# Graph attention over a dense adjacency, with residual add and layer norm

A Trainium2 kernel in raw Bass, and a series of changes to it. Each change is traced through the code, then its result is given.

The setup phase projects `x` on PE, finds maxima and exponentials, and splits the weighted features into three bf16 parts in `G` and two fp16 parts in `F`, working through four `wide` buffers of which two lie inside the `step` memory. The main phase runs 16 groups of 512 output rows, each over 16 quads of 512 neighbours. For each quad SP loads adjacency, Pool clamps it to bytes in `edge`, PE transposes it, and ACT, DVE and Pool fill one of four `step` slots with the sign of the score. DVE masks that slot with the edges in `take_step`, forms the complement in `take_rest`, and PE adds both against `G` and `F` into six PSUM banks. Counting semaphores order every hand-over, some starting at `LEAD` = 4, and `finish` normalizes a group while the next one runs.

## The reference

~~~python
import numpy as np
import jax
import jax.numpy as jnp
def _softmax(x, axis=-1):
    return jax.nn.softmax(x, axis=axis)
def _gelu(x):
    return jax.nn.gelu(x, approximate=True)
def _silu(x):
    return jax.nn.silu(x)
def _sigmoid(x):
    return jax.nn.sigmoid(x)
def _layernorm(x, axis=-1, eps=1e-05):
    m = jnp.mean(x, axis=axis, keepdims=True)
    v = jnp.var(x, axis=axis, keepdims=True)
    return (x - m) / jnp.sqrt(v + eps)
def _scatter_add(tgt, idx, src, axis=0):
    return tgt.at[idx].add(src)
def _segment_sum(src, seg, n):
    return jax.ops.segment_sum(src, seg, n)
kernel_name = 'mk_adj_resnorm_d1_adj_r2_20b569'
def setup_inputs(seed: int=0):
    np.random.seed(seed)
    _w = jnp.asarray
    def _rec_inputs():
        import jax
        import jax.numpy as jnp
        _gk = jax.random.key(seed)
        x = 0.0002141 + 1 * jax.random.normal(jax.random.fold_in(_gk, 1), (8192, 128), jnp.float32)
        _a = jax.random.bernoulli(jax.random.fold_in(_gk, 2), 0.000976562, (8192, 8192))
        _a = jnp.logical_or(_a, jnp.swapaxes(_a, -1, -2))
        _a = jnp.logical_or(_a, jnp.eye(8192, dtype=bool))
        adj = _a.astype(jnp.int32)
        return (x, adj)
    x, adj = _rec_inputs()
    def _L0_gnn_setup():
        import jax, jax.numpy as jnp
        import numpy as np
        N, IN_DIM, OUT_DIM, K = (3072, 128, 32, 4)
        NEG_SLOPE = 0.2
        key = jax.random.key(seed)
        k1, k2, k3, k4 = jax.random.split(key, 4)
        h = jax.random.normal(k1, (N, IN_DIM), dtype=jnp.float32)
        adj = jax.random.randint(k2, (N, N), 0, 2, dtype=jnp.int32)
        W = jax.random.normal(k3, (OUT_DIM * K, IN_DIM), dtype=jnp.float32) * (1.414 / np.sqrt(IN_DIM))
        a = jax.random.normal(k4, (K, 2 * OUT_DIM), dtype=jnp.float32) * (1.414 / np.sqrt(OUT_DIM))
        return {'h': h, 'adj': adj, 'W': W, 'a': a}
    _L0_gnn_all = _L0_gnn_setup()
    _L0_gnn_in = {k: v for k, v in _L0_gnn_all.items() if k in ('W', 'a')}
    del _L0_gnn_all
    return {'x': x, 'adj': adj, 'L0_gnn_W': _L0_gnn_in['W'], 'L0_gnn_a': _L0_gnn_in['a']}
def reference(x, adj, L0_gnn_W, L0_gnn_a):
    import jax
    import jax.numpy as jnp
    def _L0_gnn_ref(h, adj, W, a):
        import jax, jax.numpy as jnp
        import numpy as np
        N, IN_DIM, OUT_DIM, K = (3072, 128, 32, 4)
        NEG_SLOPE = 0.2
        n = h.shape[0]
        Wh = (h @ W.T).reshape(n, K, OUT_DIM).transpose(1, 0, 2)
        a1 = a[:, :OUT_DIM]
        a2 = a[:, OUT_DIM:]
        score_src = jnp.einsum('knd,kd->kn', Wh, a1)[:, :, None]
        score_dst = jnp.einsum('knd,kd->kn', Wh, a2)[:, None, :]
        e = jax.nn.leaky_relu(score_src + score_dst, NEG_SLOPE)
        e = jnp.where((adj == 0)[None, :, :], -jnp.inf, e)
        alpha = jax.nn.softmax(e, axis=-1)
        alpha = jnp.nan_to_num(alpha, nan=0.0)
        h_prime = jnp.einsum('kij,kjd->kid', alpha, Wh)
        return h_prime.transpose(1, 0, 2).reshape(n, K * OUT_DIM)
    x = _layernorm(x + _L0_gnn_ref(x, adj, L0_gnn_W, L0_gnn_a), axis=-1)
    return x
_drawn_inputs = setup_inputs
def setup_inputs(seed=0):
    import zlib
    import numpy as np
    out = dict(_drawn_inputs(seed))
    spreads = {}
    factors = {}
    for name, (base, spread) in spreads.items():
        noise = np.random.default_rng([zlib.crc32(name.encode()), seed]).standard_normal(out[name].shape)
        drawn = base * np.exp(spread * noise) if base else spread * noise
        out[name] = jnp.asarray(drawn.astype(out[name].dtype))
    for name, factor in factors.items():
        out[name] = (out[name] * factor).astype(out[name].dtype)
    return out
~~~

## The kernel

This version passes the check below.

~~~python
from contextlib import ExitStack
import concourse.bass as bass
from concourse import mybir
def gat_layernorm(nc, x, adj, W, a, out):
    fp32, bf16, fp16, i32 = mybir.dt.float32, mybir.dt.bfloat16, mybir.dt.float16, mybir.dt.int32
    u8, i8, fp8 = mybir.dt.uint8, mybir.dt.int8, mybir.dt.float8e4
    ALU = mybir.AluOpType
    ACT = mybir.ActivationFunctionType
    AX = mybir.AxisListType
    P = 128
    N, D_IN = x.shape
    HEADS, D_OUT = a.shape[0], a.shape[1] // 2
    D_ALL = HEADS * D_OUT
    SLOPE, EPS = 0.2, 1e-5
    STEEP = 2.0 ** 40
    EXPONENT_BITS = 0x7F800000
    TINY = 1e-37
    ONES = 0x01010101
    U, E = 2, 2
    IB = U * E
    ROWS = IB * P
    GROUPS = N // ROWS
    QUADS = N // ROWS
    JB = N // P
    TJ = 4
    NW = 4
    XT = N // ROWS
    NA = 4
    N8 = 2
    NS = 4
    NL = 2
    WORDS = ROWS * IB // 4
    HC = D_OUT + 1
    BP, FP = 3, 2
    BC, FC = BP * HC, FP * HC
    CH = BC + FC
    CHUNKS = IB * HEADS
    PER_BANK = 512 // CH
    BANKS = -(-CHUNKS // PER_BANK)
    USED = PER_BANK * CH
    PC = D_ALL + 2 * HEADS
    DVE_TILES = [(n, 3) for n in range(IB)]
    POOL_TILES = [(3, 2), (3, 1)]
    ACT_TILES = [(n, h) for n in range(IB) for h in range(HEADS) if (n, h) not in DVE_TILES + POOL_TILES]
    ctx = ExitStack()
    with ctx:
        def sb(name, shape, dt):
            return ctx.enter_context(nc.sbuf_tensor(name, shape, dt))
        def sem(name):
            return ctx.enter_context(nc.semaphore(name))
        G_words = sb("G", [P, JB, HEADS * BC], bf16)
        G = G_words[:, :, :].rearrange("p j (h s c) -> p j h s c", h=HEADS, s=BP)
        F = sb("F", [P, JB, HEADS, FP, HC], fp16)
        s_all = sb("s_all", [P, 2, HEADS, ROWS], fp32)
        adj_t = sb("adj_t", [P, NA, IB, ROWS], i32)
        edge = sb("edge", [P, N8, IB, ROWS], i8)
        step = sb("step", [P, NS, HEADS, WORDS], i32)
        rest = sb("rest", [P, NL, HEADS, WORDS], i32)
        xr = sb("xr", [P, 2, IB, D_IN], fp32)
        res, y = xr[:, 0], xr[:, 1]
        edge16 = edge[:, :, :, :].bitcast(bf16)
        step_u8, step_f8, rest_f8 = (
            t[:, :, :, :].bitcast(dt).rearrange("p n h (u i e) -> p n h u i e", u=U, e=E)
            for t, dt in ((step, u8), (step, fp8), (rest, fp8)))
        S_words = step[:, :, :, :].rearrange("p n h w -> p (n h w)").bitcast(fp32)
        w_sb, identf, proj = S_words[:, 0:D_IN], S_words[:, D_IN:D_IN + P], S_words[:, D_IN + P:D_IN + P + PC]
        a_blk = sb("a_blk", [P, 2 * HEADS], fp32)
        identb = sb("identb", [P, P], bf16)
        zeros = sb("zeros", [P, 2], bf16)
        s_row = S_words[0:HEADS, D_IN + P + PC:D_IN + P + PC + 2 * ROWS].rearrange("p (n r) -> p n r", n=2)
        sd = sb("sd", [P, JB, 2 * HEADS], fp32)
        d_steep, d_neg = sd[:, :, 0:HEADS], sd[:, :, HEADS:2 * HEADS]
        Bv, Fv = (s_all[:, 1, h, 0:JB * HEADS].rearrange("p (j h) -> p j h", h=HEADS) for h in range(2))
        alpha = sb("alpha", [P, JB, HEADS], fp32)
        beta = sb("beta", [P, JB, HEADS], fp32)
        d_part = sb("d_part", [P, HEADS], fp32)
        d_max = sb("d_max", [P, HEADS], fp32)
        wh_part = sb("wh_part", [P, 2 * XT], fp32)
        wh_big = sb("wh_big", [P, 2], fp32)
        sigma = sb("sigma", [P, 2], fp32)
        late = sb("late", [P, CHUNKS * CH], fp32)
        WIDE = TJ * HEADS * 2 * HC
        in_S = D_IN + P + PC + 2 * ROWS
        wide = [part.rearrange("p (t h k c) -> p t h k c", t=TJ, h=HEADS, k=2)
                for start, words in ((0, late), (in_S, S_words))
                for part in (words[:, start + n * WIDE:start + (n + 1) * WIDE] for n in range(NW // 2))]
        xT = late[:, 0:2 * ROWS].rearrange("p (n r) -> p n r", n=2)
        acc_sb = late[:, :].rearrange("p (k c) -> p k c", c=CH)
        rden = sb("rden", [P, IB, HEADS], fp32)
        stats = sb("stats", [P, IB, 6], fp32)
        mv = sb("mv", [P, IB, 2], fp32)
        rstd = sb("rstd", [P, IB], fp32)
        eps_t = sb("eps_t", [P, 1], fp32)
        half_t = sb("half_t", [P, IB], fp32)
        Wh = G_words[:, :, :].bitcast(fp32)[:, :, 0:D_ALL]
        bank = [ctx.enter_context(nc.psum_tensor(f"bank{n}", [P, 512], fp32)) for n in range(8)]
        acc, tr, sp = bank[0:BANKS], bank[BANKS:8], bank[BANKS - 2:BANKS]
        edgeT16 = [t[:, :].bitcast(bf16).rearrange("p (u i) -> p u i", u=U) for t in tr]
        edgeT = [t[:, :].bitcast(i32).unsqueeze(1).to_broadcast([P, HEADS, WORDS]) for t in tr]
        sT = nc.dram_tensor("sT_scratch", [HEADS, N], fp32, kind="Internal").ap()
        x_v = x.rearrange("(t u p e) f -> t p u e f", u=U, p=P, e=E)
        o_v = out.rearrange("(t u p e) f -> t p u e f", u=U, p=P, e=E)
        adj_v = adj.rearrange("(g u p e) (q n) -> g q p u e n", u=U, p=P, e=E, n=ROWS)
        sT_v = sT.rearrange("h (t n) -> t h n", n=ROWS)
        def blocks(t):
            return t.rearrange("p (u e) f -> p u e f", u=U)
        consts_set = sem("consts_set")
        w_loaded = sem("w_loaded")
        x_loaded = [sem(f"x_loaded{n}") for n in range(2)]
        xT_psum = sem("xT_psum")
        xT_copied = sem("xT_copied")
        wT_psum = sem("wT_psum")
        proj_set = sem("proj_set")
        wh_psum = sem("wh_psum")
        wh_copied = sem("wh_copied")
        s_copied = sem("s_copied")
        s_stored = sem("s_stored")
        s_loaded = [sem(f"s_loaded{n}") for n in range(2)]
        d_part_set = sem("d_part_set")
        d_max_set = sem("d_max_set")
        args_set = sem("args_set")
        exps_set = sem("exps_set")
        wide_set = sem("wide_set")
        part_set = sem("part_set")
        f_set = sem("f_set")
        rest1_set = sem("rest1_set")
        rest2_set = sem("rest2_set")
        adj_loaded = [sem(f"adj_loaded{n}") for n in range(NA)]
        edge_set = sem("edge_set")
        transposed = sem("transposed")
        act_compared = sem("act_compared")
        dve_compared = sem("dve_compared")
        pool_compared = sem("pool_compared")
        step_set = sem("step_set")
        step_taken = sem("step_taken")
        rest_set = sem("rest_set")
        rest_done = sem("rest_done")
        acc_done = sem("acc_done")
        acc_dve = sem("acc_dve")
        acc_act = sem("acc_act")
        res_loaded = sem("res_loaded")
        var_set = sem("var_set")
        rstd_set = sem("rstd_set")
        y_set = sem("y_set")
        stored = sem("stored")
        dve_chain = sem("dve_chain")
        def chunks_of(b):
            return min(PER_BANK, CHUNKS - b * PER_BANK)
        def quad_no(g, q):
            return g * QUADS + q
        def at(eng, n):
            return n if isinstance(n, int) else eng.snap(n)
        block = ctx.enter_context(nc.Block())
        LEAD = 4
        def done(n):
            return n + LEAD
        @block.sync
        def _(sync):
            sync.sem_inc(stored, 16 * LEAD)
            sync.sem_inc(s_stored, 16 * LEAD)
            sync.dma_start(w_sb, W[:, :]).then_inc(w_loaded, 16)
            sync.wait_ge(consts_set, 1)
            for h in range(HEADS):
                for side in range(2):
                    sync.dma_start(a_blk[h * D_OUT:(h + 1) * D_OUT, side * HEADS + h:side * HEADS + h + 1],
                                   a[h:h + 1, side * D_OUT:(side + 1) * D_OUT].rearrange("o n -> n o")
                                   ).then_inc(w_loaded, 16)
            def x_tile(t, n, waits):
                if waits:
                    sync.wait_ge(xT_psum, t - 1)
                sync.dma_start(blocks(xr[:, n]), x_v[t]).then_inc(x_loaded[n], 16)
            def s_store(t, n):
                sync.wait_ge(s_copied, done(t + 1))
                sync.dma_start(sT_v[t], s_row[:, n]).then_inc(s_stored, 16)
            x_tile(0, 0, False)
            x_tile(1, 1, False)
            with sync.Fori(0, XT // 2 - 1) as u:
                t = 2 * u
                for n in range(2):
                    x_tile(t + n + 2, n, True)
                    s_store(t + n, n)
            for n in range(2):
                s_store(XT - 2 + n, n)
            sync.wait_ge(s_stored, 16 * done(XT))
            def load_s(g, n):
                src = sT_v[g].unsqueeze(0).to_broadcast([P, HEADS, ROWS])
                sync.dma_start(s_all[:, n], src).then_inc(s_loaded[n], 16)
            def load_adj(g, q):
                sync.wait_ge(edge_set, done(at(sync, quad_no(g, q) - NA + 1)))
                for u in range(U):
                    sync.dma_start(adj_t[:, q % NA, u * E:(u + 1) * E], adj_v[g, q, :, u]).then_inc(adj_loaded[q % NA], 16)
            CLOSED = 13
            def group(g, n, first=False, last=False):
                for q in range(QUADS):
                    load_adj(g, q)
                    if q == CLOSED:
                        if first:
                            sync.wait_ge(part_set, done(3 * (JB // TJ)))
                        else:
                            sync.wait_ge(y_set, done(g))
                            sync.dma_start(o_v[g - 1], blocks(y)).then_inc(stored, 16)
                        if not last:
                            load_s(g + 1, 1 - n)
                        sync.dma_start(blocks(res), x_v[g]).then_inc(res_loaded, 16)
            load_s(0, 0)
            group(0, 0, first=True)
            with sync.Fori(0, GROUPS // 2 - 1) as u:
                g = 2 * u + 1
                group(g, 1)
                group(g + 1, 0)
            group(GROUPS - 1, 1, last=True)
            sync.wait_ge(y_set, done(GROUPS))
            sync.dma_start(o_v[GROUPS - 1], blocks(y)).then_inc(stored, 16)
            sync.wait_ge(stored, 16 * done(GROUPS))
        @block.gpsimd
        def _(pool):
            pool.sem_inc(edge_set, LEAD)
            nc.gpsimd.memset(a_blk[:, :], 0.0)
            nc.gpsimd.memset(zeros[:, :], 0.0)
            nc.gpsimd.memset(eps_t[:, :], EPS)
            nc.gpsimd.memset(half_t[:, :], -0.5)
            nc.gpsimd.memset(identb[:, :], 0.0)
            nc.gpsimd.memset(identf, 0.0).then_inc(consts_set, 1)
            pool.wait_ge(consts_set, 1)
            nc.gpsimd.affine_select(out=identb[:, :], in_=identb[:, :], compare_op=ALU.not_equal, fill=1.0,
                                    base=0, pattern=[[-1, P]], channel_multiplier=1).then_inc(consts_set, 1)
            nc.gpsimd.affine_select(out=identf, in_=identf, compare_op=ALU.not_equal, fill=1.0,
                                    base=0, pattern=[[-1, P]], channel_multiplier=1).then_inc(consts_set, 1)
            pool.wait_ge(d_part_set, 1)
            nc.gpsimd.partition_all_reduce(d_max[:, :], d_part[:, :], P, bass.bass_isa.ReduceOp.max).then_inc(d_max_set, 1)
            pool.wait_ge(d_part_set, 2)
            nc.gpsimd.partition_all_reduce(wh_big[:, 1:2], wh_big[:, 0:1], P, bass.bass_isa.ReduceOp.max).then_inc(d_max_set, 1)
            with pool.Fori(0, JB // TJ // NW) as u:
                m = NW * u
                for n in range(NW):
                    pool.wait_ge(part_set, done(3 * m + NW + n + 1))
                    nc.gpsimd.tensor_tensor(wide[n][:, :, :, 0], wide[n][:, :, :, 0], G[:, bass.ds((m + n) * TJ, TJ), :, 1, :],
                                            ALU.subtract).then_inc(rest2_set, 1)
            def take_edges(k):
                pool.wait_ge(adj_loaded[k % NA], 16 * U * (k // NA + 1))
                if k >= N8:
                    pool.wait_ge(transposed, k - N8 + 1)
                nc.gpsimd.tensor_scalar(edge[:, k % N8], adj_t[:, k % NA], 1.0, -1.0, ALU.min, ALU.max).then_inc(edge_set, 1)
            def inverse_deviation(g):
                pool.wait_ge(var_set, g + 1)
                nc.gpsimd.tensor_tensor(rstd[:, :], mv[:, :, 1], half_t[:, :], ALU.pow).then_inc(rstd_set, 1)
            for k in range(N8):
                take_edges(k)
            if POOL_TILES:
                pool.wait_ge(part_set, done(3 * (JB // TJ)))
                pool.wait_ge(f_set, JB // TJ)
            for g in range(GROUPS):
                if POOL_TILES:
                    pool.wait_ge(s_loaded[g % 2], 16 * (g // 2 + 1))
                for q in range(QUADS):
                    k = quad_no(g, q)
                    if POOL_TILES:
                        if k >= NS:
                            pool.wait_ge(rest_done, k - NS + 1)
                        for n, h in POOL_TILES:
                            last = nc.gpsimd.tensor_scalar(step_u8[:, k % NS, h, n // E, :, n % E], s_all[:, g % 2, h],
                                                           d_neg[:, q * IB + n, h:h + 1], None, ALU.is_ge)
                        last.then_inc(pool_compared, 1)
                    if k + N8 < GROUPS * QUADS:
                        if DVE_TILES:
                            pool.wait_ge(dve_compared, k + 1)
                        take_edges(k + N8)
                    if q == 9 and g > 0:
                        inverse_deviation(g - 1)
            inverse_deviation(GROUPS - 1)
        @block.scalar
        def _(act):
            for ready in (part_set, xT_copied, s_copied, acc_act):
                act.sem_inc(ready, LEAD)
            act.wait_ge(wT_psum, 1)
            nc.scalar.copy(proj, sp[0][:, 0:PC]).then_inc(proj_set, 1)
            with act.Fori(0, XT // 2) as u:
                t = 2 * u
                for n in range(2):
                    act.wait_ge(xT_psum, t + n + 1)
                    if n == 0:
                        act.wait_ge(wh_psum, done(t))
                    nc.scalar.copy(xT[:, n], tr[n][:, :]).then_inc(xT_copied, 1)
                for n in range(2):
                    act.wait_ge(wh_psum, done(t + n + 1))
                    act.wait_ge(s_stored, 16 * done(t))
                    nc.scalar.copy(s_row[:, n], sp[n][0:HEADS, :]).then_inc(s_copied, 1)
            act.wait_ge(args_set, 1)
            nc.scalar.activation(Bv[:, :, :], Bv[:, :, :], ACT.Exp)
            nc.scalar.activation(Fv[:, :, :], Fv[:, :, :], ACT.Exp, scale=SLOPE)
            nc.scalar.activation(alpha[:, :, :], alpha[:, :, :], ACT.Exp)
            nc.scalar.activation(beta[:, :, :], beta[:, :, :], ACT.Exp).then_inc(exps_set, 1)
            with act.Fori(0, JB // TJ // NW) as u:
                m = NW * u
                for part, ready in ((0, wide_set), (1, rest1_set), (2, rest2_set)):
                    for n in range(NW):
                        act.wait_ge(ready, m + n + 1)
                        blk = bass.ds((m + n) * TJ, TJ)
                        last = nc.scalar.copy(G[:, blk, :, part, :], wide[n][:, :, :, 0])
                        if part == 0:
                            last = nc.scalar.activation(F[:, blk, :, 0, :], wide[n][:, :, :, 1], ACT.Copy,
                                                        scale=sigma[:, 0:1])
                        last.then_inc(part_set, 1)
            act.wait_ge(part_set, done(3 * (JB // TJ)))
            act.wait_ge(f_set, JB // TJ)
            def take_sums(g):
                act.wait_ge(acc_done, g + 1)
                act.wait_ge(y_set, done(g))
                for b in range(BANKS // 2, BANKS):
                    n_ch = chunks_of(b)
                    nc.scalar.copy(late[:, b * USED:b * USED + n_ch * CH], acc[b][:, 0:n_ch * CH]).then_inc(acc_act, 1)
            def group(g, n, first=False):
                act.wait_ge(s_loaded[n], 8 * (g + 2 - n))
                for q in range(QUADS):
                    if not first or q >= NS:
                        act.wait_ge(rest_done, at(act, quad_no(g, q) - NS + 1))
                    for b, h in ACT_TILES:
                        last = nc.scalar.activation(step_u8[:, q % NS, h, b // E, :, b % E], s_all[:, n, h], ACT.Sigmoid,
                                                    scale=STEEP, bias=d_steep[:, q * IB + b, h:h + 1])
                    last.then_inc(act_compared, 1)
                    if q == 1 and not first:
                        take_sums(g - 1)
            group(0, 0, first=True)
            with act.Fori(0, GROUPS // 2 - 1) as u:
                g = 2 * u + 1
                group(g, 1)
                group(g + 1, 0)
            group(GROUPS - 1, 1)
            take_sums(GROUPS - 1)
        @block.vector
        def _(dve):
            links = [0]
            def link(ins):
                links[0] += 1
                ins.then_inc(dve_chain, 1)
                return links[0]
            for ready in (wh_copied, acc_dve, y_set):
                dve.sem_inc(ready, LEAD)
            with dve.Fori(0, XT // 2) as u:
                t = 2 * u
                for n in range(2):
                    dve.wait_ge(wh_psum, done(t + n + 1))
                    for half in range(2):
                        src = acc[2 * n + half][:, 0:2 * PC].rearrange("p (b c) -> p b c", b=2)
                        blk = bass.ds((t + n) * IB + 2 * half, 2)
                        nc.vector.tensor_copy(Wh[:, blk, :], src[:, :, 0:D_ALL])
                        nc.vector.tensor_reduce(wh_part[:, bass.ds(2 * (t + n) + half, 1)], src[:, :, 0:D_ALL], AX.XY,
                                                ALU.max, apply_absolute_value=True)
                        nc.vector.tensor_copy(sd[:, blk, :], src[:, :, D_ALL:PC]).then_inc(wh_copied, 1)
            dve.wait_ge(wh_copied, done(2 * XT))
            s_c, d_c = sd[:, :, 0:HEADS], sd[:, :, HEADS:2 * HEADS]
            nc.vector.tensor_reduce(d_part[:, :], d_c.rearrange("p j h -> p h j"), AX.X, ALU.max).then_inc(d_part_set, 1)
            dve.wait_ge(dve_chain, link(nc.vector.tensor_reduce(wh_big[:, 0:1], wh_part[:, :], AX.X, ALU.max)))
            nc.vector.tensor_scalar(wh_big[:, 0:1], wh_big[:, 0:1], 1.0, None, ALU.max).then_inc(d_part_set, 1)
            dve.wait_ge(d_max_set, 1)
            D_b = d_max[:, :].unsqueeze(1).to_broadcast([P, JB, HEADS])
            nc.vector.tensor_tensor(Bv[:, :, :], d_c, D_b, ALU.subtract)
            nc.vector.tensor_tensor(Fv[:, :, :], d_c, D_b, ALU.subtract)
            dve.wait_ge(dve_chain, link(nc.vector.tensor_tensor(alpha[:, :, :], s_c, D_b, ALU.add)))
            dve.wait_ge(dve_chain, link(nc.vector.scalar_tensor_tensor(
                beta[:, :, :], alpha[:, :, :], SLOPE, alpha[:, :, :], ALU.mult, ALU.max)))
            zs = late[:, 0:JB * HEADS].rearrange("p (j h) -> p j h", h=HEADS)
            dve.wait_ge(dve_chain, link(nc.vector.tensor_tensor(zs, alpha[:, :, :], beta[:, :, :], ALU.subtract)))
            dve.wait_ge(dve_chain, link(nc.vector.scalar_tensor_tensor(
                beta[:, :, :], alpha[:, :, :], SLOPE, beta[:, :, :], ALU.mult, ALU.subtract)))
            dve.wait_ge(dve_chain, link(nc.vector.tensor_scalar(d_steep, d_neg, STEEP, None, ALU.mult)))
            nc.vector.tensor_scalar(d_neg, d_neg, -1.0, None, ALU.mult)
            nc.vector.tensor_copy(alpha[:, :, :], zs).then_inc(args_set, 1)
            dve.wait_ge(d_max_set, 2)
            dve.wait_ge(dve_chain, link(nc.vector.tensor_scalar(
                sigma[:, 0:1].bitcast(i32), wh_big[:, 1:2].bitcast(i32), EXPONENT_BITS, None, ALU.bitwise_and)))
            dve.wait_ge(dve_chain, link(nc.vector.tensor_scalar(sigma[:, 1:2], sigma[:, 0:1], 2.0 ** -14, None, ALU.mult)))
            dve.wait_ge(dve_chain, link(nc.vector.reciprocal(sigma[:, 0:1], sigma[:, 1:2])))
            dve.wait_ge(exps_set, 1)
            nc.vector.tensor_scalar(beta[:, :, :], beta[:, :, :], sigma[:, 1:2], None, ALU.mult)
            def weigh(m, n):
                blk = bass.ds((m + n) * TJ, TJ)
                wh = Wh[:, blk, :].rearrange("p j (h c) -> p j h c", h=HEADS)
                for k, v in enumerate((Bv, Fv)):
                    vb = v[:, blk, :]
                    nc.vector.tensor_copy(wide[n][:, :, :, k, D_OUT], vb)
                    last = nc.vector.tensor_tensor(wide[n][:, :, :, k, 0:D_OUT], wh,
                                                   vb.unsqueeze(3).to_broadcast([P, TJ, HEADS, D_OUT]), ALU.mult)
                last.then_inc(wide_set, 1)
            dve.wait_ge(args_set, 1)
            with dve.Fori(0, JB // TJ // NW) as u:
                m = NW * u
                for n in range(NW):
                    dve.wait_ge(part_set, done(3 * m - NW + n + 1))
                    weigh(m, n)
                for n in range(NW):
                    dve.wait_ge(part_set, done(3 * m + n + 1))
                    blk = bass.ds((m + n) * TJ, TJ)
                    for t in range(TJ):
                        last = nc.vector.scalar_tensor_tensor(
                            F[:, (m + n) * TJ + t, :, 1, :], wide[n][:, t, :, 1], sigma[:, 0:1],
                            F[:, (m + n) * TJ + t, :, 0, :], ALU.mult, ALU.subtract)
                    last.then_inc(f_set, 1)
                    nc.vector.tensor_tensor(wide[n][:, :, :, 0], wide[n][:, :, :, 0], G[:, blk, :, 0, :],
                                            ALU.subtract).then_inc(rest1_set, 1)
            dve.wait_ge(part_set, done(3 * (JB // TJ)))
            dve.wait_ge(f_set, JB // TJ)
            def compare(g, q, n, waits=True):
                if DVE_TILES:
                    if q == 0:
                        dve.wait_ge(s_loaded[n], 8 * (g + 2 - n))
                    if waits:
                        dve.wait_ge(rest_done, at(dve, quad_no(g, q) - NS + 1))
                    for b, h in DVE_TILES:
                        last = nc.vector.tensor_scalar(step_u8[:, q % NS, h, b // E, :, b % E], s_all[:, n, h],
                                                       d_neg[:, q * IB + b, h:h + 1], None, ALU.is_ge)
                    last.then_inc(dve_compared, 1)
            def take_step(g, q):
                nth = at(dve, quad_no(g, q) + 1)
                dve.wait_ge(transposed, nth)
                dve.wait_ge(act_compared, nth)
                if POOL_TILES:
                    dve.wait_ge(pool_compared, nth)
                if DVE_TILES:
                    dve.wait_ge(dve_compared, nth)
                nc.vector.tensor_tensor(step[:, q % NS], step[:, q % NS], edgeT[q % 2],
                                        ALU.bitwise_and).then_inc(step_set, 1)
            def take_rest(g, q, waits=True):
                nth = at(dve, quad_no(g, q) + 1)
                dve.wait_ge(step_set, nth)
                if waits:
                    dve.wait_ge(rest_done, at(dve, quad_no(g, q) - NL + 1))
                nc.vector.scalar_tensor_tensor(rest[:, q % NL], step[:, q % NS], ONES, edgeT[q % 2],
                                               ALU.bitwise_xor, ALU.bitwise_and).then_inc(rest_set, 1)
            CHAIN0, CHAIN_STEP = links[0], 10
            def finish(g):
                got = [0]
                def then(ins):
                    got[0] += 1
                    ins.then_inc(dve_chain, 1)
                def wait_last():
                    dve.wait_ge(dve_chain, CHAIN0 + g * CHAIN_STEP + got[0])
                rows = bass.ds(g * IB, IB)
                def per_row(v, width):
                    return v.rearrange("p b h -> p (b h)").unsqueeze(2).to_broadcast([P, CHUNKS, width])
                top, low = acc_sb[:, :, 0:HC], acc_sb[:, :, BC:BC + HC]
                dve.wait_ge(acc_act, done((g + 1) * (BANKS - BANKS // 2)))
                dve.wait_ge(acc_dve, done((g + 1) * (BANKS // 2)))
                nc.vector.tensor_tensor(low, low, acc_sb[:, :, BC + HC:CH], ALU.add)
                then(nc.vector.tensor_tensor(top, top, acc_sb[:, :, HC:2 * HC], ALU.add))
                yield
                wait_last()
                then(nc.vector.tensor_tensor(top, top, acc_sb[:, :, 2 * HC:BC], ALU.add))
                yield
                wait_last()
                nc.vector.tensor_tensor(low, low, per_row(beta[:, rows, :], HC), ALU.mult)
                then(nc.vector.tensor_tensor(top, top, per_row(alpha[:, rows, :], HC), ALU.mult))
                yield
                wait_last()
                then(nc.vector.tensor_tensor(top, top, low, ALU.add))
                yield
                wait_last()
                then(nc.vector.tensor_scalar(rden[:, :, :], top[:, :, D_OUT].rearrange("p (b h) -> p b h", h=HEADS),
                                             TINY, None, ALU.max))
                yield
                wait_last()
                then(nc.vector.reciprocal(rden[:, :, :], rden[:, :, :]))
                yield
                wait_last()
                dve.wait_ge(stored, 16 * done(g))
                then(nc.vector.tensor_tensor(y.rearrange("p b (h c) -> p (b h) c", h=HEADS), top[:, :, 0:D_OUT],
                                             per_row(rden[:, :, :], D_OUT), ALU.mult))
                yield
                wait_last()
                dve.wait_ge(res_loaded, 16 * g + 16)
                then(nc.vector.tensor_tensor(y, y, res, ALU.add))
                yield
                wait_last()
                for b in range(IB):
                    last = nc.vector.bn_stats(stats[:, b], y[:, b])
                then(last)
                wait_last()
                yield
                for b in range(IB):
                    last = nc.vector.bn_aggr(mv[:, b], stats[:, b])
                then(last)
                yield
                wait_last()
                assert got[0] == CHAIN_STEP
                nc.vector.tensor_scalar(mv[:, :, 1], mv[:, :, 1], EPS, None, ALU.add).then_inc(var_set, 1)
                for _ in range(4):
                    yield
                dve.wait_ge(rstd_set, g + 1)
                for b in range(IB):
                    last = nc.vector.tensor_scalar(y[:, b], y[:, b], mv[:, b, 0:1], rstd[:, b:b + 1],
                                                   ALU.subtract, ALU.mult)
                last.then_inc(y_set, 1)
            def take_sums(g):
                dve.wait_ge(acc_done, g + 1)
                for b in range(BANKS // 2):
                    nc.vector.tensor_copy(late[:, b * USED:(b + 1) * USED], acc[b][:, 0:USED]).then_inc(acc_dve, 1)
            def group(g, n, first=False, last=False):
                closing = iter(()) if first else finish(g - 1)
                for q in range(QUADS):
                    take_step(g, q)
                    if q + 1 < QUADS:
                        compare(g, q + 1, n, waits=not first or q + 1 >= NS)
                    elif not last:
                        compare(g + 1, 0, 1 - n)
                    if q == 0 and not first:
                        take_sums(g - 1)
                    elif q > 0:
                        next(closing, None)
                    take_rest(g, q, waits=not first or q >= NL)
                    if q > 0:
                        next(closing, None)
                for _ in closing:
                    pass
            compare(0, 0, 0, waits=False)
            group(0, 0, first=True)
            with dve.Fori(0, GROUPS // 2 - 1) as u:
                g = 2 * u + 1
                group(g, 1)
                group(g + 1, 0)
            group(GROUPS - 1, 1, last=True)
            take_sums(GROUPS - 1)
            for _ in finish(GROUPS - 1):
                pass
        @block.tensor
        def _(pe):
            pe.sem_inc(wh_psum, LEAD)
            pe.wait_ge(consts_set, 3)
            pe.wait_ge(w_loaded, 16 * (1 + 2 * HEADS))
            nc.tensor.transpose(sp[0][:, 0:P], w_sb, identf)
            nc.tensor.matmul(sp[0][:, P:PC], w_sb, a_blk[:, :], start=True, stop=True).then_inc(wT_psum, 1)
            pe.wait_ge(proj_set, 1)
            with pe.Fori(0, XT // 2) as u:
                t = 2 * u
                for n in range(2):
                    pe.wait_ge(x_loaded[n], 8 * t + 16)
                    pe.wait_ge(xT_copied, done(t))
                    for b in range(IB):
                        last = nc.tensor.transpose(tr[n][:, b * P:(b + 1) * P], xr[:, n, b], identf)
                    last.then_inc(xT_psum, 1)
                for n in range(2):
                    pe.wait_ge(xT_copied, done(t + n + 1))
                    if n == 0:
                        pe.wait_ge(wh_copied, done(2 * t))
                        pe.wait_ge(s_copied, done(t))
                    for b in range(IB):
                        nc.tensor.matmul(acc[2 * n + b // 2][:, (b % 2) * PC:(b % 2 + 1) * PC],
                                         xT[:, n, b * P:(b + 1) * P], proj, start=True, stop=True)
                    nc.tensor.matmul(sp[n][0:HEADS, :], proj[:, D_ALL:D_ALL + HEADS], xT[:, n],
                                     start=True, stop=True).then_inc(wh_psum, 1)
            def transpose_edges(q):
                for u in range(U):
                    for b in range(IB):
                        last = nc.tensor.transpose(edgeT16[q % 2][:, u, b * P:(b + 1) * P],
                                                   edge16[:, q % N8, b, u * P:(u + 1) * P], identb[:, :])
                last.then_inc(transposed, 1)
            def add_quad(q, matrix, values, width, first):
                for n in range(IB):
                    for h in range(HEADS):
                        for b in range(IB):
                            c = b * HEADS + h
                            col = c % PER_BANK * CH + first
                            last = nc.tensor.matmul(acc[c // PER_BANK][:, col:col + width],
                                                    matrix[:, h, n // E, b * P:(b + 1) * P, n % E],
                                                    values[:, q * IB + n, h].rearrange("p s c -> p (s c)"),
                                                    start=False, stop=False, skip_group_check=True)
                return last
            def open_sums(g):
                pe.wait_ge(acc_dve, done(g * (BANKS // 2)))
                pe.wait_ge(acc_act, done(g * (BANKS - BANKS // 2)))
                for b in range(BANKS):
                    nc.tensor.matmul(acc[b][:, USED:USED + 2], identb[:, :], zeros[:, :], start=True, stop=False,
                                     skip_group_check=True)
            def close_sums():
                for b in range(BANKS):
                    last = nc.tensor.matmul(acc[b][:, USED:USED + 2], identb[:, :], zeros[:, :], start=False, stop=True,
                                            skip_group_check=True)
                last.then_inc(acc_done, 1)
            def group(g, last=False):
                open_sums(g)
                for q in range(QUADS):
                    k = quad_no(g, q)
                    pe.wait_ge(step_set, at(pe, k + 1))
                    pe.sem_inc(step_taken, 1)
                    add_quad(q, step_f8[:, q % NS], G, BC, 0)
                    pe.wait_ge(rest_set, at(pe, k + 1))
                    if q + 2 < QUADS or not last:
                        pe.wait_ge(edge_set, done(at(pe, k + 3)))
                        transpose_edges(q + 2)
                    else:
                        pe.sem_inc(step_taken, 1)
                    add_quad(q, rest_f8[:, q % NL], F, FC, BC).then_inc(rest_done, 1)
                close_sums()
            pe.wait_ge(s_copied, done(XT))
            for k in range(2):
                pe.wait_ge(edge_set, done(k + 1))
                transpose_edges(k)
            pe.wait_ge(part_set, done(3 * (JB // TJ)))
            pe.wait_ge(f_set, JB // TJ)
            with pe.Fori(0, GROUPS - 1) as g:
                group(g)
            group(GROUPS - 1, last=True)
_INS = ["x", "adj", "L0_gnn_W", "L0_gnn_a"]
def kernel(**inputs):
    import numpy as np
    import concourse.bacc as bacc
    from concourse.bass_utils import run_bass_kernel_spmd
    nc = bacc.Bacc("TRN2", target_bir_lowering=False, num_devices=1)
    arrays, args = {}, []
    for name in _INS:
        v = np.ascontiguousarray(inputs[name])
        arrays[f"in_{name}"] = v
        args.append(nc.dram_tensor(f"in_{name}", v.shape, mybir.dt.from_np(v.dtype), kind="ExternalInput").ap())
    shape = inputs["x"].shape
    args.append(nc.dram_tensor("out", shape, mybir.dt.float32, kind="ExternalOutput").ap())
    gat_layernorm(nc, *args)
    r = run_bass_kernel_spmd(nc, [arrays], core_ids=[0])
    return r.results[0]["out"]
~~~

## The check

Each version is built for the chip and then run in the instruction-level simulator with its race detector on. The run must end, and the outputs must be finite and agree with the reference within bounds. A version can fail by a data race (a PSUM bank conflict among them), a semaphore race, a deadlock, NaN or inf, wrong values, a read of memory that it has not written, or a refusal by the build. The simulator fills memory that was never written with NaN and refuses most reads of bytes that still belong to an earlier tile.

## Change 1, to the kernel above

This one passes the check and is taken as given; a later change starts from it.

~~~diff
--- before.py
+++ after.py
@@ -259,7 +259,7 @@
                             pool.wait_ge(rest_done, k - NS + 1)
                         for n, h in POOL_TILES:
                             last = nc.gpsimd.tensor_scalar(step_u8[:, k % NS, h, n // E, :, n % E], s_all[:, g % 2, h],
-                                                           d_neg[:, q * IB + n, h:h + 1], None, ALU.is_ge)
+                                                           STEEP, d_steep[:, q * IB + n, h:h + 1], ALU.mult, ALU.add)
                         last.then_inc(pool_compared, 1)
                     if k + N8 < GROUPS * QUADS:
                         if DVE_TILES:
@@ -418,8 +418,8 @@
                     dve.wait_ge(pool_compared, nth)
                 if DVE_TILES:
                     dve.wait_ge(dve_compared, nth)
-                nc.vector.tensor_tensor(step[:, q % NS], step[:, q % NS], edgeT[q % 2],
-                                        ALU.bitwise_and).then_inc(step_set, 1)
+                nc.vector.scalar_tensor_tensor(step[:, q % NS], edgeT[q % 2], ONES, step[:, q % NS],
+                                               ALU.bitwise_and, ALU.bitwise_and).then_inc(step_set, 1)
             def take_rest(g, q, waits=True):
                 nth = at(dve, quad_no(g, q) + 1)
                 dve.wait_ge(step_set, nth)
~~~

## Change 2, to the kernel above

~~~diff
--- before.py
+++ after.py
@@ -39,8 +39,8 @@
     BANKS = -(-CHUNKS // PER_BANK)
     USED = PER_BANK * CH
     PC = D_ALL + 2 * HEADS
-    DVE_TILES = [(n, 3) for n in range(IB)]
-    POOL_TILES = [(3, 2), (3, 1)]
+    DVE_TILES = [(n, 3) for n in range(IB)] + [(3, 2), (3, 1)]
+    POOL_TILES = []
     ACT_TILES = [(n, h) for n in range(IB) for h in range(HEADS) if (n, h) not in DVE_TILES + POOL_TILES]
     ctx = ExitStack()
     with ctx:
~~~

The two Pool comparison tiles move to the Vector engine, leaving `POOL_TILES` empty. Two things are to be checked: whether tiles `(3, 2)` and `(3, 1)` of `step_u8` are written and counted in `dve_compared` before `take_step` reads them, and whether `take_edges` keeps every wait that `edge` and `adj_t` need once the waits under `POOL_TILES` drop out.

`compare` loops over `DVE_TILES`, now six entries, and raises `dve_compared` once, on the sixth write. `ACT_TILES` keeps ten, so 6 + 10 = 16 tiles cover `IB` times `HEADS`. The Trainium skill (PSUM — Partial Sum Buffer) states that VectorE's queue is strict FIFO and that an increment on an engine instruction fires at its completion. Quad `k` gives increment `k + 1`, the `nth` that `take_step` awaits. Both tiles are written and counted in time.

`take_edges(k)` writes `edge` slot `k % 2` after `transposed` reaches `k - 1`, the transpose of quad `k - 2`, and reads `adj_t` after 32 increments per load, two transfers of 16. Neither wait sits under `POOL_TILES`. The waits that vanish, on `part_set`, `f_set`, `s_loaded` and `rest_done`, guard `s_all` and `step`, which Pool's group loop no longer touches; DVE has its own wait on all four. Through `transposed`, `dve_compared` at `k + 1` needs edges only through quad `k - 1`, made at Pool's trip `k - 3` or before its loop, and DVE's wait on `rstd_set` in the group loop stands behind the comparison that Pool's trip `q` = 9 awaits before it raises that count, so no circle closes.

Verdict: it passes the check.

Result: the version passed the check.

## Change 3, on top of change 2

~~~diff
--- before.py
+++ after.py
@@ -133,6 +133,7 @@
         pool_compared = sem("pool_compared")
         step_set = sem("step_set")
         step_taken = sem("step_taken")
+        step_done = sem("step_done")
         rest_set = sem("rest_set")
         rest_done = sem("rest_done")
         acc_done = sem("acc_done")
@@ -246,9 +247,6 @@
                 nc.gpsimd.tensor_tensor(rstd[:, :], mv[:, :, 1], half_t[:, :], ALU.pow).then_inc(rstd_set, 1)
             for k in range(N8):
                 take_edges(k)
-            if POOL_TILES:
-                pool.wait_ge(part_set, done(3 * (JB // TJ)))
-                pool.wait_ge(f_set, JB // TJ)
             for g in range(GROUPS):
                 if POOL_TILES:
                     pool.wait_ge(s_loaded[g % 2], 16 * (g // 2 + 1))
@@ -256,7 +254,7 @@
                     k = quad_no(g, q)
                     if POOL_TILES:
                         if k >= NS:
-                            pool.wait_ge(rest_done, k - NS + 1)
+                            pool.wait_ge(step_done, k - NS + 1)
                         for n, h in POOL_TILES:
                             last = nc.gpsimd.tensor_scalar(step_u8[:, k % NS, h, n // E, :, n % E], s_all[:, g % 2, h],
                                                            d_neg[:, q * IB + n, h:h + 1], None, ALU.is_ge)
@@ -313,7 +311,7 @@
                 act.wait_ge(s_loaded[n], 8 * (g + 2 - n))
                 for q in range(QUADS):
                     if not first or q >= NS:
-                        act.wait_ge(rest_done, at(act, quad_no(g, q) - NS + 1))
+                        act.wait_ge(step_done, at(act, quad_no(g, q) - NS + 1))
                     for b, h in ACT_TILES:
                         last = nc.scalar.activation(step_u8[:, q % NS, h, b // E, :, b % E], s_all[:, n, h], ACT.Sigmoid,
                                                     scale=STEEP, bias=d_steep[:, q * IB + b, h:h + 1])
@@ -405,7 +403,7 @@
                     if q == 0:
                         dve.wait_ge(s_loaded[n], 8 * (g + 2 - n))
                     if waits:
-                        dve.wait_ge(rest_done, at(dve, quad_no(g, q) - NS + 1))
+                        dve.wait_ge(step_done, at(dve, quad_no(g, q) - NS + 1))
                     for b, h in DVE_TILES:
                         last = nc.vector.tensor_scalar(step_u8[:, q % NS, h, b // E, :, b % E], s_all[:, n, h],
                                                        d_neg[:, q * IB + b, h:h + 1], None, ALU.is_ge)
@@ -474,8 +472,8 @@
                 for b in range(IB):
                     last = nc.vector.bn_stats(stats[:, b], y[:, b])
                 then(last)
-                wait_last()
-                yield
+                yield
+                wait_last()
                 for b in range(IB):
                     last = nc.vector.bn_aggr(mv[:, b], stats[:, b])
                 then(last)
@@ -553,7 +551,7 @@
                         last = nc.tensor.transpose(edgeT16[q % 2][:, u, b * P:(b + 1) * P],
                                                    edge16[:, q % N8, b, u * P:(u + 1) * P], identb[:, :])
                 last.then_inc(transposed, 1)
-            def add_quad(q, matrix, values, width, first):
+            def add_quad(q, matrix, values, width, first, free):
                 for n in range(IB):
                     for h in range(HEADS):
                         for b in range(IB):
@@ -563,7 +561,7 @@
                                                     matrix[:, h, n // E, b * P:(b + 1) * P, n % E],
                                                     values[:, q * IB + n, h].rearrange("p s c -> p (s c)"),
                                                     start=False, stop=False, skip_group_check=True)
-                return last
+                last.then_inc(free, 1)
             def open_sums(g):
                 pe.wait_ge(acc_dve, done(g * (BANKS // 2)))
                 pe.wait_ge(acc_act, done(g * (BANKS - BANKS // 2)))
@@ -581,14 +579,14 @@
                     k = quad_no(g, q)
                     pe.wait_ge(step_set, at(pe, k + 1))
                     pe.sem_inc(step_taken, 1)
-                    add_quad(q, step_f8[:, q % NS], G, BC, 0)
+                    add_quad(q, step_f8[:, q % NS], G, BC, 0, step_done)
                     pe.wait_ge(rest_set, at(pe, k + 1))
                     if q + 2 < QUADS or not last:
                         pe.wait_ge(edge_set, done(at(pe, k + 3)))
                         transpose_edges(q + 2)
                     else:
                         pe.sem_inc(step_taken, 1)
-                    add_quad(q, rest_f8[:, q % NL], F, FC, BC).then_inc(rest_done, 1)
+                    add_quad(q, rest_f8[:, q % NL], F, FC, BC, rest_done)
                 close_sums()
             pe.wait_ge(s_copied, done(XT))
             for k in range(2):
~~~

Slots of `step` are now released by a new `step_done`, raised after the first `add_quad`, and a `yield` moves ahead of a `wait_last()` in `finish`. Two things are to be checked: whether `bn_aggr` still waits for every `bn_stats` write to `stats`, and whether `take_rest` has finished reading a `step` slot before any engine waiting on `step_done` overwrites it.

The fourth `bn_stats` carries the chain increment through `then(last)`, the ninth of `CHAIN_STEP` = 10. `got[0]` is still 9 when the generator resumes after `yield`, so `wait_last()` emits a wait for `CHAIN0 + g * CHAIN_STEP + 9` directly ahead of the four `bn_aggr`. Other DVE work slips in between, but `bn_aggr` keeps its wait.

Once masked, slot 0 of `step` has two readers for quad 0: PE's first `add_quad` and DVE's `take_rest`. DVE runs `take_step`, which raises `step_set` to 1, then six `compare` writes for quad 1, and only then `take_rest`. PE waits for `step_set` at 1, runs the first `add_quad` and raises `step_done` to 1; its wait on `rest_set` stands after that call.

ACT fills slots 0 to 3 without a wait on `step_done`, and for quad 4 waits for `step_done` at 4 - 4 + 1 = 1. That count reaches back to DVE's `take_step` and no further. ACT's Sigmoid write into slot 0 is therefore unordered against `take_rest` reading the same slot, a data race that could mix quads 0 and 4 in `rest`.

Verdict: it fails with a data race.

Result: the version failed with a data race.

~~~text
RaceCondition: Single-core race (core 0)
WRITE(step) without proper synchronization with prior op READ(step) which is DVE instruction #270, but this WRITE is only synchronized with DVE instructions through #263.
Prior Instruction I-3406 : DVE TensorScalarPtr wait:S[step_set]>=1 out=[dt.int32@rest_set:[[4096, 128], [1, 2048]]] in=[dt.int32@step_set:[[8192, 128], [1, 2048]], 16843009, dt.int32@bank6_set:[[512, 128], [0, 4], [1, 512]]] op0=AluOpType.bitwise_xor reverse0=False op1=AluOpType.bitwise_and reverse1=False apply_transpose=False is_tensor_scalar_addr=False is_scalar_tensor_tensor=True is_tensor_tensor_scan=False negate_second_output=False  update:S[rest_set]++1
[cut]
~~~

## Change 4, on top of change 1

~~~diff
--- before.py
+++ after.py
@@ -40,7 +40,7 @@
     USED = PER_BANK * CH
     PC = D_ALL + 2 * HEADS
     DVE_TILES = [(n, 3) for n in range(IB)]
-    POOL_TILES = [(3, 2), (3, 1)]
+    POOL_TILES = [(3, 2), (2, 2), (3, 1), (2, 1)]
     ACT_TILES = [(n, h) for n in range(IB) for h in range(HEADS) if (n, h) not in DVE_TILES + POOL_TILES]
     ctx = ExitStack()
     with ctx:
@@ -246,9 +246,6 @@
                 nc.gpsimd.tensor_tensor(rstd[:, :], mv[:, :, 1], half_t[:, :], ALU.pow).then_inc(rstd_set, 1)
             for k in range(N8):
                 take_edges(k)
-            if POOL_TILES:
-                pool.wait_ge(part_set, done(3 * (JB // TJ)))
-                pool.wait_ge(f_set, JB // TJ)
             for g in range(GROUPS):
                 if POOL_TILES:
                     pool.wait_ge(s_loaded[g % 2], 16 * (g // 2 + 1))
@@ -259,7 +256,7 @@
                             pool.wait_ge(rest_done, k - NS + 1)
                         for n, h in POOL_TILES:
                             last = nc.gpsimd.tensor_scalar(step_u8[:, k % NS, h, n // E, :, n % E], s_all[:, g % 2, h],
-                                                           STEEP, d_steep[:, q * IB + n, h:h + 1], ALU.mult, ALU.add)
+                                                           d_neg[:, q * IB + n, h:h + 1], None, ALU.is_ge)
                         last.then_inc(pool_compared, 1)
                     if k + N8 < GROUPS * QUADS:
                         if DVE_TILES:
~~~

Pool takes four tiles instead of two, compares with `is_ge` again, and loses its waits on `part_set` and `f_set` before the group loop. Two things are to be checked: whether Pool's first writes to `step_u8` come after the last reads of the `wide` buffers sharing those bytes, and whether the `ONES` mask kept in `take_step` preserves the `is_ge` bytes.

Tile `(3, 2)` of slot 0 covers words 1280 to 1535 of `S_words`, the upper half of head 2. `wide[2]` begins at `in_S` = 128 + 128 + 136 + 1024 = 1416 and is 1056 words long, so the two share words 1416 to 1535. In the last setup trip, `m` = 12, ACT raises `part_set` in three rounds of four, the last giving counts 45 to 48. Pool's last subtraction waits for `done(3 * m + NW + n + 1)` = `done(44)`, the end of the second round.

The third round's `nc.scalar.copy` reads `wide[2]` again for `G`. Between that subtraction and its first comparison Pool waits only for `adj_loaded` and for `s_loaded[0]` at 16, and SP starts `load_s(0, 0)` on `s_stored`, not on `part_set`. With `k` = 0 there is no `rest_done` wait either. Pool's `is_ge` write into `step` is unordered against ACT's read of those words: a data race.

Clamped adjacency bytes are 0 or 1, so `ONES` changes none of them, and `is_ge` bytes of 0 or 1 survive the mask. That place holds.

Verdict: it fails with a data race.

Result: the version failed with a data race.

~~~text
RaceCondition: Single-core race (core 0)
WRITE(step) without proper synchronization with prior op READ(step) which is Activation instruction #100, but this WRITE is only synchronized with Activation instructions through #97.
Prior Instruction I-3301 : ACT TensorCopy out=[dt.bfloat16@G_set:R[Activation_tmp_3306][[25344, 128], [99, 16], [1, 33]]] in=[dt.float32@step_set+1416:[[8192, 128], [66, 16], [1, 33]]]  update:S[part_set]++1
[cut]
~~~
